# A change to a kernel

A Trainium2 kernel in raw Bass. Each change is traced through the code before it is run; then its result is given, and at the end why.

## The inputs

From the reference program:

~~~python
kernel_name = 'mk_decoder_postln_d2_seqx_r4_7ba8ce'
~~~

The reference program's inputs, by name, type and shape:

~~~text
x: float32 [4, 512, 256]
ctx_1024: float32 [4, 512, 256]
L0_attn_W_el: float32 [256, 24]
L0_attn_b_el: float32 [24]
L0_attn_W_le: float32 [24, 256]
L0_attn_b_le: float32 [256]
L0_xattn_Wq_c: float32 [256, 256]
L0_xattn_bq_c: float32 [256]
L0_xattn_Wk_s: float32 [256, 256]
L0_xattn_bk_s: float32 [256]
L0_xattn_Wv_s: float32 [256, 256]
L0_xattn_bv_s: float32 [256]
L0_xattn_Wq_s: float32 [256, 256]
L0_xattn_bq_s: float32 [256]
L0_xattn_Wk_c: float32 [256, 256]
L0_xattn_bk_c: float32 [256]
L0_xattn_Wv_c: float32 [256, 256]
L0_xattn_bv_c: float32 [256]
L0_xattn_Wg: float32 [256, 512]
L0_xattn_bg: float32 [256]
L0_ffn_combine_weights: float32 [2048, 8]
L0_ffn_top_idx: int32 [512, 8]
L0_ffn_W1: float32 [8, 256, 1024]
L0_ffn_b1: float32 [8, 1024]
L0_ffn_W2: float32 [8, 1024, 256]
L0_ffn_b2: float32 [8, 256]
L1_attn_Wq: float32 [256, 256]
L1_attn_bq: float32 [256]
L1_attn_Wk: float32 [256, 256]
L1_attn_bk: float32 [256]
L1_attn_Wv: float32 [256, 256]
L1_attn_bv: float32 [256]
L1_attn_Wo: float32 [256, 256]
L1_attn_bo: float32 [256]
L1_xattn_Wq: float32 [256, 1024]
L1_xattn_Wk: float32 [256, 1024]
L1_xattn_Wv: float32 [256, 1024]
L1_xattn_Wo: float32 [1024, 256]
L1_xattn_bo: float32 [256]
L1_ffn_gate_weight: float32 [32, 256]
L1_ffn_gate_up_proj: float32 [32, 384, 256]
L1_ffn_down_proj: float32 [32, 256, 192]
~~~

## The kernel

This version passes the check below. Parts that the changes do not touch are left out, as marked.

~~~python
from contextlib import ExitStack
import numpy as np
import concourse.bass as bass
from concourse import mybir
f32, f32r, bf16, i32 = mybir.dt.float32, mybir.dt.float32r, mybir.dt.bfloat16, mybir.dt.int32
ACT = mybir.ActivationFunctionType
ALU = mybir.AluOpType
AX = mybir.AxisListType
P = 128
B, S, D = 4, 512, 256
NT = B * S // P
TB = S // P
DC = D // P
# ... lines 14 to 17 left out
E1, F1, CAP, TOPK = 32, 192, 256, 8
# ... lines 19 to 22 left out
class Signal:
    def __init__(self, kit, name, keys=None, step=1):
        self.sem = kit.ctx.enter_context(kit.nc.semaphore(name))
        self.step, self.at, self.fixed, self.count = step, {}, [], 0
        self.plan(keys or [])
    def plan(self, keys):
        for key in keys:
            assert key not in self.at, key
            self.fixed.append(key)
            self.at[key] = self.step * len(self.fixed)
    def __getitem__(self, key):
        return self.at[key]
    def inc(self, key):
        if self.count == len(self.fixed):
            self.plan([key])
        assert self.fixed[self.count] == key, (self.fixed[self.count], key)
        self.count += 1
        return self.step
# ... lines 41 to 43 left out
        self.full = kit.ctx.enter_context(kit.nc.semaphore(f"bank{n}_full"))
        self.free = kit.ctx.enter_context(kit.nc.semaphore(f"bank{n}_free"))
        self.full_at, self.free_at, self.filled, self.taken = {}, {}, 0, 0
    def use(self, key, takers=1, counted=True):
        before = self.taken
        assert key not in self.full_at, key
        self.filled += counted
        self.full_at[key] = self.filled
        self.taken += takers
        self.free_at[key] = self.taken
        return before
class Kit:
    def __init__(self, nc, ctx, T, out):
        self.nc, self.ctx, self.T, self.out = nc, ctx, T, out
        self.used = {}
        self.bank = [Bank(self, n) for n in range(8)]
        self.own = {e: Signal(self, "own_" + e) for e in ("dve", "act", "pool")}
        self.rows_d = nc.dram_tensor("rows_scratch", (B * S, GW), f32, kind="Internal").ap()
        self.tokens_d = nc.dram_tensor("tokens_scratch", (B * S, D + E1), f32, kind="Internal").ap()
        self.acc_d = [nc.dram_tensor("acc_scratch%d" % z, (B * S + CAP, D), f32, kind="Internal").ap() for z in range(2)]
        self.hop_d = nc.dram_tensor("hop_scratch", (2, 2, H1, 3 * D // H1, S), f32, kind="Internal").ap()
        self.rinv_d = nc.dram_tensor("rinv_scratch", (2, S), f32, kind="Internal").ap()
        self.slot_d = nc.dram_tensor("slot_scratch", (E1 * CAP,), f32, kind="Internal").ap()
        self.X = self.sb("X", [P, NT, D])
        self.ident = self.sb("ident", [P, P])
# ... lines 69 to 73 left out
        self.mhalf = self.sb("mhalf", [P, NT])
        self.idx, self.last_sidx = self.sb("idx", [P, E0 * CT0], i32), self.sb("last_sidx", [P, CT0], i32)
        self.idx_in = Signal(self, "idx_in", ["idx"], step=16)
        self.rows_in, self.sums_in = Signal(self, "rows_in", step=16), Signal(self, "sums_in", step=16)
# ... lines 78 to 80 left out
        self.averaged, self.rooted = Signal(self, "averaged"), Signal(self, "rooted")
        self.tables_in = Signal(self, "tables_in", step=16)
# ... lines 83 to 88 stand in the diff
    def sb(self, name, shape, dt=f32, where=None):
        self.used[name] = self.used.get(name, 0) + 1
        if self.used[name] > 1:
            name += "_use%d" % self.used[name]
        where = self.ctx if where is None else where
        return where.enter_context(self.nc.sbuf_tensor(name, shape, dt))[tuple(slice(None) for _ in shape)]
# ... lines 95 to 106 left out
        kit = Kit(nc, ctx, T, out)
# ... lines 108 to 112 left out
    nc, X = kit.nc, kit.X
    A, V, G, SP = nc.scalar, nc.vector, nc.gpsimd, nc.sync
    own, g_own, averaged, rooted, sums_in = kit.own["dve"], kit.own["pool"], kit.averaged, kit.rooted, kit.quarter_in
# ... lines 116 to 175 left out
    kit.until_mixture, kit.until_gated = ExitStack(), ExitStack()
    def sb(name, shape, dt=f32):
        return kit.sb(name, shape, dt, kit.until_gated)
    def pair(name, shape):
        return kit.pair(name, shape, kit.until_gated)
    kit.stage0 = {"W1": kit.sb("stage1", [P, DC, F0], f32, kit.until_mixture), "W2": kit.sb("stage2", [P, FC0, D], f32, kit.until_mixture)}
    kit.names2 = ("Wk_s", "Wv_s", "Wq_c", "Wq_s", "Wk_c", "Wv_c", "Wg")
    kit.W2 = {n: pair("w_" + n, [P, 2 * DC if n == "Wg" else DC, D]) for n in kit.names2}
    room = [kit.stage0["W1"].rearrange("p c f -> p (c f)"), kit.stage0["W2"].rearrange("p c d -> p (c d)")]
    kit.stage2 = {}
    for n, name in enumerate(kit.names2):
        size = 2 * DC * D if name == "Wg" else DC * D
        kit.stage2[name] = room[n // 4][:, n % 4 * DC * D:n % 4 * DC * D + size].rearrange("p (c d) -> p c d", d=D)
    kit.xp, kit.bq, kit.bgh = pair("xp", [P, DC, S]), sb("bq", [P, 2, DC]), sb("bgh", [P, DC])
    kit.src_high2 = Signal(kit, "src_high", [(k, w) for k in range(B) for w in ("x0", "x1")])
    kit.ctxp, kit.ctxT, kit.bias0 = pair("ctxp", [P, DC, S]), sb("ctxT", [P, DC, S]), sb("bias0", [P, 7, DC])
    kit.staged2 = [Signal(kit, "staged%d" % z, kit.names2[3 * z:3 + 4 * z], step=16) for z in range(2)]
    kit.w_high2, kit.w_low2 = Signal(kit, "w_high", kit.names2), Signal(kit, "w_low", kit.names2)
    kit.ctx_in, kit.ctx_high, kit.ctx_low = Signal(kit, "ctx_in", range(B), step=16), Signal(kit, "ctx_high", range(B)), Signal(kit, "ctx_low", range(B))
    kit.bias_in = Signal(kit, "bias0_in", ["bias0"], step=16)
def spectral(kit):
    nc, T, X, ident, bank = kit.nc, kit.T, kit.X, kit.ident, kit.bank
    PE, A, V, G, SP = nc.tensor, nc.scalar, nc.vector, nc.gpsimd, nc.sync
    summed, stats, mv, veps, rstd, mhalf = kit.summed, kit.stats, kit.mv, kit.veps, kit.rstd, kit.mhalf
    own, g_own = kit.own["dve"], kit.own["pool"]
    before_gated(kit)
    names2, stage, W2, staged2, w_high2, w_low2 = kit.names2, kit.stage2, kit.W2, kit.staged2, kit.w_high2, kit.w_low2
    with ExitStack() as ph:
        def sb(name, shape, dt=f32):
            return kit.sb(name, shape, dt, ph)
        first, fmask, work5 = sb("first", [5, 1024]), sb("fmask", [5, 1024]), sb("work5", [5, 1024])
# ... lines 207 to 213 left out
        xT = [sb("xT%d" % z, [P, DC, S]) for z in range(3)]
# ... lines 215 to 218 left out
        small = [(ident, T["ident"]), (first, bass.AP(T["x"].tensor, 0, [[0, 5], [1, 1024]])), (fmask, T["fmask"]), (fconst, T["fconst"]), (kcols, T["kcols"]),
                 (basis, T["basis"]), (w_el, T["W_el"]), (w_le, T["W_le"]), (b_el, T["b_el"]), (golay, T["golay"]), (sel, T["sel"])]
# ... lines 221 to 238 left out
        def pe():
            def turn(b, key="x"):
                if key == "x":
                    PE.wait_ge(x_in[b].sem, x_in[b]["x"])
                else:
                    PE.wait_ge(normed.sem, normed[b])
                for c in range(DC):
                    n = bank[c].use((key, b))
                    if n:
                        PE.wait_ge(bank[c].free, n)
                    for t in range(TB):
                        m = PE.transpose(bank[c].ap[:, t * P:(t + 1) * P], X[:, b * TB + t, c * P:(c + 1) * P], ident)
                    m.then_inc(bank[c].full, 1)
# ... lines 252 to 288 left out
            def weight(k):
# ... lines 290 to 323 left out
        def act():
# ... lines 325 to 334 left out
            def take_weights(name):
                here, z = stage[name], names2.index(name) // 3 > 0
# ... lines 337 to 348 left out
            A.wait_ge(own.sem, own["count"])
# ... lines 350 to 377 left out
            V.tensor_scalar(first, first, mm1[:, 1:2], mm1[:, 3:4], ALU.add, ALU.mult).then_inc(own.sem, own.inc("first"))
            V.wait_ge(own.sem, own["first"])
# ... lines 380 to 385 left out
            V.tensor_scalar(mm1[:, 6:7], mm1[:, 6:7], 1.0, None, ALU.max).then_inc(own.sem, own.inc("count"))
# ... lines 387 to 497 left out
        kit.added1 = {(k, z): (bank[5 + z].free, bank[5 + z].free_at["y", k]) for k in range(B) for z in range(2)}
        kit.source_taken = [(bank[c].free, bank[c].free_at["next", 0]) for c in range(DC)]
# ... lines 500 to 504 left out
def gated(kit):
    nc, T, X, ident, bank = kit.nc, kit.T, kit.X, kit.ident, kit.bank
    PE, A, V, G, SP = nc.tensor, nc.scalar, nc.vector, nc.gpsimd, nc.sync
    summed, stats, mv, veps, rstd, mhalf = kit.summed, kit.stats, kit.mv, kit.veps, kit.rstd, kit.mhalf
    own, g_own, averaged, rooted = kit.own["dve"], kit.own["pool"], kit.averaged, kit.rooted
    W, ctxp, ctxT, bias0, w_low, ctx_in, ctx_high, ctx_low = kit.W2, kit.ctxp, kit.ctxT, kit.bias0, kit.w_low2, kit.ctx_in, kit.ctx_high, kit.ctx_low
    with ExitStack() as ph:
        def sb(name, shape, dt=f32):
            return kit.sb(name, shape, dt, ph)
# ... lines 514 to 541 left out
        def pe():
# ... lines 543 to 547 left out
            def turn(k):
                PE.wait_ge(kit.normed1.sem, kit.normed1[k])
                for c in range(DC):
                    bk = bank[(Q_BANK, K_BANKS[0])[c]]
                    n = bk.use(("x", k))
                    if n:
                        PE.wait_ge(bk.free, n)
                    for t in range(TB):
                        m = PE.transpose(bk.ap[:, t * P:(t + 1) * P], X[:, k * TB + t, c * P:(c + 1) * P], ident)
                    m.then_inc(bk.full, 1)
# ... lines 558 to 602 left out
            def weigh(k, d, kt):
                tbk = bank[K_BANKS[kt % 2]]
                PE.wait_ge(tbk.free, tbk.free_at["T", k, d, kt])
                for c in range(DC):
                    bk = bank[O_BANKS[c]]
                    if kt == 0:
                        PE.wait_ge(bk.free, bk.use(("O", k, d)))
                        PE.wait_ge(bk.free, bk.free_at["V", k, d, c])
                    m = group(bk.ap, [(cut(Vp[d], slice(None), kt, slice(c * P, (c + 1) * P)), PT[t_buf(k, d, kt)])], kt == 0, kt == TB - 1)
                    if kt == TB - 1:
                        m.then_inc(bk.full, 1)
# ... lines 614 to 912 left out
def mixture(kit):
    nc, T, X, ident, bank = kit.nc, kit.T, kit.X, kit.ident, kit.bank
    PE, A, V, G, SP = nc.tensor, nc.scalar, nc.vector, nc.gpsimd, nc.sync
    own, rows_d, acc_d, idx = kit.own["dve"], kit.rows_d, kit.acc_d[0], kit.idx
    with ExitStack() as ph:
        def sb(name, shape, dt=f32):
            return kit.sb(name, shape, dt, ph)
# ... lines 920 to 958 left out
            def turn(e):
                z = e % 2
                PE.wait_ge(gathered[z].sem, gathered[z][e, CT0 - 1])
                for c in range(DC):
                    PE.wait_ge(bank[c].free, bank[c].use(("rows", e)))
                    for t in range(CT0):
                        m = PE.transpose(bank[c].ap[:, t * P:(t + 1) * P], rows[z][:, t, c * P:(c + 1) * P], ident)
                    m.then_inc(bank[c].full, 1)
# ... lines 967 to 1050 left out
        def dve():
# ... lines 1052 to 1065 left out
            def compare(e, t):
# ... lines 1067 to 1072 left out
                here, col = tok_row[z][:, t * P:(t + 1) * P], tok_col[:, e * CT0 + t:e * CT0 + t + 1]
# ... lines 1074 to 1188 left out
        kit.last_merged = last.free, last.free_at["merge", E0 - 1, CT0 - 1]
        kit.first_added = [(bank[j].free, bank[j].free_at["first", j]) for j in range(TB)]
# ... lines 1191 to 1194 left out
def self_heads(kit):
    nc, T, X, ident, bank = kit.nc, kit.T, kit.X, kit.ident, kit.bank
    PE, A, V, G, SP = nc.tensor, nc.scalar, nc.vector, nc.gpsimd, nc.sync
    summed, stats, mv, veps, rstd, mhalf = kit.summed, kit.stats, kit.mv, kit.veps, kit.rstd, kit.mhalf
    own, g_own, averaged, rooted, hop_d = kit.own["dve"], kit.own["pool"], kit.averaged, kit.rooted, kit.hop_d
    HD, HG = D // H1, 2
# ... lines 1201 to 1203 left out
    STEPS = H1 * TB
    HS, QUARTERS = 4, 4
    SPAN = HS * TB
    ST_LAG = SPAN + 7
    OUT_LAG = ST_LAG + 4
    NHI, NFULL = 4, TB - 1
    END = B * STEPS
    with ExitStack() as ph:
        def sb(name, shape, dt=f32):
            return kit.sb(name, shape, dt, ph)
# ... lines 1214 to 1220 left out
        ST, STp = [sb("ST%d" % z, [P, S]) for z in range(NFULL)], [pair("STp%d" % z, [P, S]) for z in range(NHI)]
# ... lines 1222 to 1229 left out
        cs, xT, part = sb("cs", [P, 2, S]), sb("xT", [P, DC, S]), sb("part", [P, DC, S])
# ... lines 1231 to 1244 left out
        table = kit.tables_in["s4", len(tables) - 1]
# ... lines 1246 to 1248 left out
        low = Signal(kit, "s4_low", [u for u in range(END) if not whole[u]])
# ... lines 1250 to 1261 left out
        based = Signal(kit, "based", [(b, t) for b in range(B) for t in range(TB)])
# ... lines 1263 to 1267 left out
        MAX_BANKS, ST_BANKS, OUT_BANKS, ROW_BANK, SPARE = (bank[0], bank[1]), (bank[2], bank[3]), (bank[4], bank[5]), bank[6], bank[7]
# ... lines 1269 to 1296 left out
        def pe():
# ... lines 1298 to 1302 left out
            def turn(b, c):
                if c == 0:
                    PE.wait_ge(normed.sem, normed[b])
                PE.wait_ge(SPARE.free, SPARE.use(("x1", b, c)))
                for t in range(TB):
                    m = PE.transpose(SPARE.ap[:, t * P:(t + 1) * P], X[:, b * TB + t, c * P:(c + 1) * P], ident)
                m.then_inc(SPARE.full, 1)
# ... lines 1310 to 1346 left out
                    PE.wait_ge(v_zeroed.sem, v_zeroed["V"])
# ... lines 1348 to 1527 left out
        def stack_rows(engine, b, i, n):
            hs = slice(i * HS, (i + 1) * HS)
            for k in range(2):
                first = k * n * HD
                engine.dma_start(plain((rows_q, rows_k)[n][2 * k * HD:2 * (k + 1) * HD, hs]), hop_d[b % 2, n, hs, first:first + 2 * HD].rearrange("h f s -> f h s")).then_inc(stacked[i].sem, stacked[i].step)
        def dve():
# ... lines 1534 to 1545 left out
            for s in range(FIRST, LAST):
# ... lines 1547 to 1604 left out
                            V.wait_ge(v_zeroed.sem, v_zeroed["V"])
# ... lines 1606 to 1610 left out
                for g in range(GROUPS):
                    b = of_batch(s, (g + 1) * HG * TB + OUT_LAG + 2)
                    if b is not None:
                        V.wait_ge(SPARE.full, SPARE.full_at["o", b, g])
                        o = SPARE.ap.rearrange("p (t k x) -> p t k x", t=TB, k=HG)
                        cols = att[:, :, g * HG * HD:(g + 1) * HG * HD].rearrange("p t (k f) -> p t k f", k=HG)
# ... lines 1617 to 1628 left out
                for z in range(2):
                    b = of_finished(s, 8 + z)
                    if b is not None:
                        tiles = (2 * z, 2 * z + 1)
# ... lines 1633 to 1679 left out
                    m.then_inc(v_zeroed.sem, v_zeroed.inc("V"))
                    G.wait_ge(v_zeroed.sem, v_zeroed["V"])
# ... lines 1682 to 1742 left out
        kit.scored = [(ST_BANKS[v % 2].full, ST_BANKS[v % 2].full_at["scores", v]) for v in (END - 2, END - 1)]
        kit.values_read = weighed.sem, weighed[END - 1]
# ... lines 1745 to 1750 stand in the diff
    summed, stats, mv, veps, rstd, mhalf = kit.summed, kit.stats, kit.mv, kit.veps, kit.rstd, kit.mhalf
    own, g_own, averaged, rooted = kit.own["dve"], kit.own["pool"], kit.averaged, kit.rooted
    HD, N, GROUPS, SLOTS = 64, 512, H1 // 2, 4
    MAX_ROW, ROWS = HD, HD + 1
    STEPS = H1 * TB
    ROW_LAG, ST_LAG, OUT_LAG = 4, 7, 10
    NHI, NFULL, NRAW, FOLD = 3, 2, 3, 16
    END = B * STEPS
    LOW_SHARE = False
    with ExitStack() as ph:
        def sb(name, shape, dt=f32):
            return kit.sb(name, shape, dt, ph)
# ... lines 1763 to 1776 left out
        ST, STp = [sb("ST%d" % z, [P, S]) for z in range(NFULL)], [pair("STp%d" % z, [P, S]) for z in range(NHI)]
        V_hi = sb("V_hi", [P, TB, H1, HD + 1], f32r)
# ... lines 1779 to 1784 stand in the diff
        left_normed = Signal(kit, "left_normed", range(TB))
# ... lines 1786 to 1800 left out
        low_by = [("dve" if u % 4 == 3 and LOW_SHARE else "pool") for u in range(END)]
        low = {e: Signal(kit, "s5_low_" + e, [u for u in range(END) if low_by[u] == e]) for e in ("dve", "pool")}
# ... lines 1803 to 1807 left out
        based = Signal(kit, "s5_based", [(b, t) for b in range(B) for t in range(TB)])
        rooted.plan(["left"] + [("s5", b) for b in range(B)])
        averaged.plan([("left", t) for t in range(TB)] + [("s5", b, t) for b in range(B) for t in range(TB)])
        MAX_BANKS, ST_BANKS, OUT_BANKS, ROW_BANK, SPARE = (bank[0], bank[1]), (bank[2], bank[3]), (bank[4], bank[5]), bank[6], bank[7]
# ... lines 1812 to 1821 left out
        OUTS = ((58, 0, 0), (STEPS + 1, 0, 1), (STEPS + 24, 1, 0), (STEPS + 25, 1, 1))
# ... lines 1823 to 1831 stand in the diff
                    m = PE.matmul(out, lhs, rhs, start=n == 0, stop=n == len(seq) - 1)
                return m
            def left_turn(c):
                PE.wait_ge(kit.att_left[0], kit.att_left[1])
                PE.wait_ge(OUT_BANKS[c].free, OUT_BANKS[c].use(("left", c)))
                for t in range(TB):
                    m = PE.transpose(OUT_BANKS[c].ap[:, t * P:(t + 1) * P], left_att[:, t, c * P:(c + 1) * P], ident)
                m.then_inc(OUT_BANKS[c].full, 1)
            def left_outs(z):
                for c in range(DC):
                    PE.wait_ge(OUT_BANKS[c].free, OUT_BANKS[c].free_at["left", c])
                OUT_BANKS[z].use(("left outs", z))
# ... lines 1844 to 1847 left out
            def turn(b, c):
                if c == 0 and b < B - 1:
                    PE.wait_ge(own.sem, own["s4 normed", b, TB - 1])
                elif c == 0:
                    PE.wait_ge(left_normed.sem, left_normed[TB - 1])
                PE.wait_ge(SPARE.free, SPARE.use(("x2", b, c)))
                for t in range(TB):
                    m = PE.transpose(SPARE.ap[:, t * P:(t + 1) * P], X[:, b * TB + t, c * P:(c + 1) * P], ident)
                m.then_inc(SPARE.full, 1)
# ... lines 1857 to 1880 left out
            for s in range(FIRST, LAST):
# ... lines 1882 to 1885 left out
                    PE.wait_ge(v_ones.sem, v_ones["V"])
# ... lines 1887 to 1933 left out
                for c in range(DC):
                    b = of_batch(s, 56 + c - STEPS)
                    if b is not None:
                        turn(b, c)
# ... lines 1938 to 1941 left out
                for r, of in ((3, "q"), (5, "k")):
                    p = of_group(s, r)
                    if p is not None:
                        pair_product(*p, of)
                if s in LEFT_OUTS:
                    left_outs(LEFT_OUTS.index(s))
                for r, n, z in OUTS:
# ... lines 1949 to 1954 stand in the diff
            engine.dma_start(kit.tokens_d[:, 0:D].rearrange("(t p) d -> p t d", p=P)[:, tiles, :], X[:, tiles, :]).then_inc(kit.rows1_in.sem, kit.rows1_in.inc(b))
        def store_sums(engine, b):
            engine.wait_ge(own.sem, own["s5 normed", b, TB - 1])
            tiles = slice(b * TB, (b + 1) * TB)
            engine.dma_start(kit.acc_d[0][0:B * S].rearrange("(t p) d -> p t d", p=P)[:, tiles, :], X[:, tiles, :]).then_inc(kit.sums1_in.sem, kit.sums1_in.inc(b))
        def head_free(engine, b, h):
            u = b * STEPS + (h - SLOTS) * TB + TB - 1
            if u >= 0:
                for v in (u - 1, u):
                    engine.wait_ge(ST_BANKS[v % 2].full, ST_BANKS[v % 2].full_at["scores", v])
        def act():
# ... lines 1966 to 1969 left out
            A.wait_ge(v_ones.sem, v_ones["V"])
            for s in range(FIRST, LAST):
# ... lines 1972 to 2012 left out
                for r, t, n, bk in VALUES:
                    b = of_batch(s, r)
                    if b is not None:
# ... lines 2016 to 2018 left out
                        A.activation(V_hi[:, t, n * 8:(n + 1) * 8, 0:HD], bk.ap.rearrange("p (h f) -> p h f", f=HD), ACT.Copy).then_inc(v_high.sem, v_high.inc((b, t, n)))
                for r, of, half in ((3, "q", 0), (5, "k", 0), (6, "q", 1), (6, "k", 1)):
                    p = of_group(s, r)
                    if p is not None:
                        b, h = p[0], 2 * p[1] + half
                        z, bk = h % SLOTS, SPARE if of == "q" else ROW_BANK
                        ps = bk.ap[half * HD:(half + 1) * HD]
                        A.wait_ge(bk.full, bk.full_at[of, b, h // 2])
                        head_free(A, b, h)
                        if of == "q":
                            A.activation(qs[z][0:HD], ps, ACT.Copy).then_inc(q_high.sem, q_high.inc((b, h)))
# ... lines 2030 to 2039 stand in the diff
                for n, name in enumerate(names):
                    if s == W_LOWS[n]:
                        V.wait_ge(w_high.sem, w_high[name])
                        V.tensor_tensor(W[name][1], stage[n], plain(W[name][0]), ALU.subtract).then_inc(w_low.sem, w_low.inc(name))
                if 0 <= s < END:
                    b, h, j = place(s)
                    bk = MAX_BANKS[s % 2]
# ... lines 2047 to 2049 left out
                    V.tensor_reduce(nmax[:, (h % 2) * TB + j:(h % 2) * TB + j + 1], bk.ap, AX.X, ALU.max, negate=True).then_inc(bk.free, 1)
# ... lines 2051 to 2071 left out
                for r, of, half in ((4, "q", 0), (6, "k", 0), (7, "q", 1), (7, "k", 1)):
                    p = of_group(s, r)
                    if p is not None:
# ... lines 2075 to 2080 left out
                        else:
                            V.wait_ge(k_high.sem, k_high[b, h])
                            V.tensor_tensor(k2[z][0:HD], ps, plain(ks[z][0:HD]), ALU.subtract).then_inc(bk.free, 1)
                u = s - INVERSE_LAG
                if 0 <= u < END and u % TB == 0:
# ... lines 2086 to 2091 left out
                if 0 <= u < END and u % TB == 0:
                    b, h, _ = place(u)
                    V.wait_ge(rinv_in[h % 2].sem, rinv_in[h % 2][b, h])
                    V.wait_ge(OUT_BANKS[h % 2].free, OUT_BANKS[h % 2].free_at["out", b, h])
# ... lines 2096 to 2101 stand in the diff
                        part = summed[:, 2 * z:2 * z + 2, :].rearrange("p t d -> p (t d)")
                        V.wait_ge(SPARE.full, SPARE.full_at["outs", b, n, z])
                        if n:
                            V.wait_ge(SPARE.free, SPARE.free_at["outs", b, 0, z])
                        else:
                            V.wait_ge(based.sem, based[b, 2 * z + 1])
                        V.tensor_tensor(part, SPARE.ap, part, ALU.add).then_inc(SPARE.free, 1)
                for z in range(2):
                    if s == 3 + z:
                        rows = summed[:, 2 * z:2 * z + 2, :].rearrange("p t d -> p (t d)")
                        V.wait_ge(OUT_BANKS[z].full, OUT_BANKS[z].full_at["left outs", z])
                        V.wait_ge(kit.based_left[0], kit.based_left[1])
                        V.tensor_tensor(rows, OUT_BANKS[z].ap, rows, ALU.add).then_inc(OUT_BANKS[z].free, 1)
# ... lines 2115 to 2121 left out
                        V.bn_aggr(mv[:, t, :], stats[:, t, :]).then_inc(averaged.sem, averaged.inc(("left", t)))
                for t in range(TB):
                    if s == 12 + t:
                        V.wait_ge(rooted.sem, rooted["left"])
# ... lines 2126 to 2170 left out
                    G.wait_ge(averaged.sem, averaged["left", TB - 1])
                    G.tensor_scalar(veps, mv[:, :, 1], EPS, None, ALU.add).then_inc(g_own.sem, g_own.inc("left veps"))
                    G.wait_ge(g_own.sem, g_own["left veps"])
                    G.tensor_tensor(rstd, veps, mhalf[:, 0:TB], ALU.pow).then_inc(rooted.sem, rooted.inc("left"))
# ... lines 2175 to 2180 left out
        def sp():
# ... lines 2182 to 2190 left out
            for s in range(FIRST, LAST):
# ... lines 2192 to 2227 left out
                if 0 <= u < END and u % TB == 0:
                    b, h, _ = place(u)
                    z = h % 2
                    SP.wait_ge(rinv_out[z].sem, rinv_out[z][b, h])
# ... lines 2232 to 2238 stand in the diff
        pool()
        sp()
        nc.all_engine_barrier()
def routed(kit):
    nc, T, X, ident, bank = kit.nc, kit.T, kit.X, kit.ident, kit.bank
    PE, A, V, G, SP = nc.tensor, nc.scalar, nc.vector, nc.gpsimd, nc.sync
    own, g_own, tokens_d, acc_d, slot_d = kit.own["dve"], kit.own["pool"], kit.tokens_d, kit.acc_d, kit.slot_d
    rows_in, gw, tri, ramp, token1, diag = kit.rows1_in, kit.gw, kit.tri, kit.ramp, kit.token1, kit.diag
    table = kit.route_in[len(kit.route_tables) - 1]
    with ExitStack() as ph:
        def sb(name, shape, dt=f32, where=ph):
            return kit.sb(name, shape, dt, where)
# ... lines 2251 to 2257 left out
        rows, RT = many(RB, "rows1_", [P, CT1, D + E1]), many(2, "RT", [P, DC, CAP])
        act_a, act_b = many(2, "act_a", [P, CAP]), many(2, "act_b", [FB, CAP])
        h_a, h_b, res = many(2, "h_a", [P, CAP]), many(2, "h_b", [FB, CAP]), many(2, "res", [P, CT1, D])
        w_in = [Signal(kit, "w1_in%d" % z, [(e, n) for e in range(z, E1, WB) for n in range(3)], step=16) for z in range(WB)]
        gathered = [Signal(kit, "gathered1_%d" % z, [(e, t) for e in range(z, E1, RB) for t in range(CT1)], step=16) for z in range(RB)]
        stored = [Signal(kit, "stored1_%d" % z, [(e, t) for e in range(z, E1, 2) for t in range(CT1)], step=16) for z in range(2)]
        silu = Signal(kit, "silu")
        def load(e):
            w = e % WB
# ... lines 2267 to 2283 stand in the diff
        hot_v = Signal(kit, "hot_v", range(4))
        slots_out = Signal(kit, "slots_out", range(4), step=16)
        slots_in = Signal(kit, "slots_in", range(4), step=16)
        def every(ap, n):
            return bass.AP(ap.tensor, ap.offset, [*ap.ap, [0, n]])
        def along(ap):
            return bass.AP(ap.tensor, ap.offset, [ap.ap[0], [0, NT], [0, 8], [1, 16]])
# ... lines 2291 to 2323 stand in the diff
                PE.wait_ge(hot_a.sem, hot_a[g])
                PE.wait_ge(hot_v.sem, hot_v[g])
                for t in range(NT):
                    m = PE.matmul(bank[1 + z].ap[:, 0:P], A_[z][:, t, :, :].rearrange("p e j -> p (e j)"), BV[z][:, t, :], start=t == 0, stop=t == NT - 1)
# ... lines 2328 to 2347 stand in the diff
                A.wait_ge(hot_b.sem, hot_b[g])
                if g > 1:
                    A.wait_ge(bank[1 + z].full, bank[1 + z].full_at["slots", g - 2])
# ... lines 2351 to 2375 stand in the diff
            V.wait_ge(kit.route_in.sem, table)
            for g in range(4):
                e8, z = slice(g * 8, g * 8 + 8), g % 2
# ... lines 2379 to 2381 left out
                V.tensor_tensor(B_[z], every(lo[:, :, e8], 16), along(ramp[:, 16:32]), ALU.is_equal).then_inc(hot_b.sem, hot_b.inc(g))
                if g > 1:
                    agree(g - 1)
# ... lines 2385 to 2412 stand in the diff
            V.wait_ge(own.sem, own["kept exp"])
            V.tensor_reduce(cols[:, 1, :], weight, AX.X, ALU.add).then_inc(own.sem, own.inc("exp sum"))
            V.wait_ge(own.sem, own["exp sum"])
            V.reciprocal(cols[:, 2, :], cols[:, 1, :]).then_inc(own.sem, own.inc("exp inverse"))
            V.wait_ge(own.sem, own["exp inverse"])
            V.tensor_tensor(weight, weight, every(cols[:, 2, :], E1), ALU.mult).then_inc(own.sem, own.inc("weight"))
        def agree(g):
            bk = bank[1 + g % 2]
            on = bass.AP(diag.tensor, diag.offset, [diag.ap[0], [1, 8], [0, 16]])
# ... lines 2422 to 2426 left out
        def addresses(g):
            here = slice(g * 16, (g + 1) * 16)
            V.wait_ge(bank[7].full, bank[7].full_at["table", g])
            V.tensor_copy(slot_n[:, g, :], bank[7].ap[:, 0:16]).then_inc(bank[7].free, 1)
            V.wait_ge(bank[7].free, bank[7].free_at["table", g])
            V.tensor_scalar(gidx[:, here], slot_n[:, g, :], -1.0, 0.0, ALU.add, ALU.max).then_inc(own.sem, own.inc(("gidx", g)))
            V.tensor_scalar(empty[:, g, :], slot_n[:, g, :], 0.5, None, ALU.is_lt).then_inc(own.sem, own.inc(("empty", g)))
            V.wait_ge(own.sem, own["empty", g])
            spare_row = bass.AP(token1.tensor, token1.offset, [token1.ap[0], [0, 8], [1, CT1]])
            pairs = empty[:, g, :].rearrange("p (e t) -> p e t", t=CT1)
            V.scalar_tensor_tensor(pairs, spare_row, float(B * S), pairs, ALU.add, ALU.mult).then_inc(own.sem, own.inc(("spare rows", g)))
# ... lines 2438 to 2443 stand in the diff
            SP.dma_start(tokens_d[:, D:].rearrange("(t p) e -> p t e", p=P), weight).then_inc(rows_in.sem, rows_in.inc("weight"))
# ... lines 2445 to 2449 left out
        def e_pe():
            def turn(e):
                z, y = e % RB, e % 2
                PE.wait_ge(gathered[z].sem, gathered[z][e, CT1 - 1])
                PE.wait_ge(bank[y].free, bank[y].use(("rows1", e)))
                for c in range(DC):
                    for t in range(CT1):
                        m = PE.transpose(bank[y].ap[:, c * CAP + t * P:c * CAP + (t + 1) * P], rows[z][:, t, c * P:(c + 1) * P], ident)
                m.then_inc(bank[y].full, 1)
# ... lines 2459 to 2540 left out
            G.wait_ge(rows_in.sem, rows_in["weight"])
# ... lines 2542 to 2574 left out
def constants():
# ... lines 2576 to 2608 left out
    tri = np.stack([np.triu(np.ones((P, P))), np.ones((P, P))], 1).astype(mybir.dt.np(bf16))
# ... lines 2610 to 2653 left out
def kernel(**inputs):
# ... lines 2655 to 2658 left out
    T = {k: nc.dram_tensor("in_" + k, v.shape, mybir.dt.from_np(v.dtype), kind="ExternalInput").ap() for k, v in arrays.items()}
# ... lines 2660 to 2663 left out
~~~

## The check

Each version is built for the chip and then run in the instruction-level simulator with its race detector on. The run must end, and the outputs must be finite and agree with the reference within bounds. A version can fail by a data race, a semaphore race, a deadlock, NaN or inf, wrong values, a read of memory that it has not written, or a refusal by the build. The simulator fills memory that was never written with NaN and refuses most reads of bytes that still belong to an earlier tile. The race detector takes semaphore waits and drains, with what follows from them, as order. Queue order serves between TensorE's matmuls and transposes, except in the row-tile case below; on another engine it does not order a compute instruction's write after an earlier compute instruction's read, whatever the distance. It also counts as data races, when nothing orders them, two engines on one PSUM bank and 32-partition quadrant, reads included; two matmuls from different row tiles of one tiling mode into one bank and quadrant; and two Pool instructions in which different Q7 cores both read or both write the same 16 partitions, the cores being counted from each operand's start partition. A wait on an engine's compute instruction covers its earlier compute instructions. Most reads of SBUF or PSUM bytes last written under another tensor's name are refused, padding included.

## Change 1, to the kernel above

~~~diff
--- before.py
+++ after.py
@@ -83,6 +83,7 @@
         self.gw, self.tri = self.sb("gw", [P, DC, E1]), self.sb("tri", [P, 2, P], bf16)
         self.ramp, self.token1, self.diag = self.sb("ramp", [P, 32]), self.sb("token1", [P, NT]), self.sb("diag", [P, 8])
         self.route_tables = tuple((d, T[n]) for d, n in ((self.gw, "gw"), (self.tri, "tri"), (self.ramp, "ramp"), (self.token1, "token1"), (self.diag, "diag")))
+        self.marks = self.sb("marks16", [P, NT, E1], bf16)
         self.route_in = Signal(self, "route_in", range(len(self.route_tables)), step=16)
         self.zeros_in = Signal(self, "zeros_in", ["zeros"], step=16)
         self.sums1_in, self.rows1_in = Signal(self, "sums1_in", range(B), step=16), Signal(self, "rows1_in", [*range(B), "weight"], step=16)
@@ -1745,6 +1746,19 @@
         kit.left = att, attT, Wo
         kit.att_left = att_done.sem, att_done[B - 1, GROUPS - 1]
         kit.based_left = based.sem, based[B - 1, TB - 1]
+def choose(kit, b):
+    V, own, marked = kit.nc.vector, kit.own["dve"], kit.marked
+    here = slice(b * TB, (b + 1) * TB)
+    for t in range(NT)[here]:
+        m = V.max(kit.top[:, t, :], kit.L[:, t, :])
+    m.then_inc(own.sem, own.inc(("top", b)))
+    V.wait_ge(own.sem, own["top", b])
+    for t in range(NT)[here]:
+        m = V.match_replace(kit.left_over[:, t % TB, :], kit.top[:, t, :], kit.L[:, t, :], -3e38)
+    m.then_inc(own.sem, own.inc(("left", b)))
+    V.wait_ge(own.sem, own["left", b])
+    V.tensor_tensor(kit.marks[:, here, :], kit.left_over, kit.L[:, here, :], ALU.not_equal).then_inc(marked.sem, marked.inc(b))
+    V.wait_ge(marked.sem, marked[b])
 def cross_heads(kit):
     nc, T, X, ident, bank = kit.nc, kit.T, kit.X, kit.ident, kit.bank
     PE, A, V, G, SP = nc.tensor, nc.scalar, nc.vector, nc.gpsimd, nc.sync
@@ -1779,6 +1793,11 @@
         srcp, ctxp = pair("srcp", [P, DC, S]), pair("ctxp", [P, DC, S])
         qs, ks = ([sb("%s%d" % (n, z), [P, S], f32r) for z in range(SLOTS)] for n in ("qs", "ks"))
         q2, k2 = ([sb("%s_%d" % (n, z), [ROWS, S], f32r) for z in range(SLOTS)] for n in ("q2", "k2"))
+        dead = X[:, 0:TB, :].rearrange("p t d -> p (t d)")
+        kit.L = dead[:, 0:NT * E1].rearrange("p (t e) -> p t e", e=E1)
+        kit.top = dead[:, 512:512 + NT * 8].rearrange("p (t k) -> p t k", k=8)
+        kit.left_over = dead[:, 640:640 + TB * E1].rearrange("p (t e) -> p t e", e=E1)
+        kit.marked = Signal(kit, "marked", range(B))
         rinv_d = kit.rinv_d
         left_att, left_attT, left_Wo = kit.left
         staged = {n: Signal(kit, "staged_" + n, ["in"], step=16) for n in names}
@@ -1823,9 +1842,34 @@
         RAW_LAG, INVERSE_LAG, RINV_OUT_LAG, RINV_LAG, ATT_LAG = 15, 17, 19, 21, 24
         W_LOWS, LEFT_TURNS, LEFT_OUTS = (-9, -9, -1), (-10, -9), (-2, -1)
         FIRST, LAST = -STEPS + 40, END + 46
+        ROUTED = ((END + OUT_LAG, (0, 1)), (END + 26, (2,)))
+        CHOSEN = ((END + 21, 0), (END + 22, 1))
+        def logit_bank(b):
+            return OUT_BANKS[b % 2]
+        def turned_bank(b, c):
+            return (MAX_BANKS, ST_BANKS)[b % 2][c]
         def nth(b, h):
             return b * H1 + h
         def pe():
+            def logits(batches):
+                PE.wait_ge(based.sem, based[B - 1, TB - 1])
+                PE.wait_ge(kit.route_in.sem, kit.route_in[len(kit.route_tables) - 1])
+                for b in batches:
+                    for c in range(DC):
+                        bk = turned_bank(b, c)
+                        PE.wait_ge(bk.free, bk.use(("x3", b, c)))
+                        for t in range(TB):
+                            m = PE.transpose(bk.ap[:, t * P:(t + 1) * P], X[:, b * TB + t, c * P:(c + 1) * P], ident)
+                        m.then_inc(bk.full, 1)
+                for b in batches:
+                    bk = logit_bank(b)
+                    PE.wait_ge(bk.free, bk.use(("logits", b)))
+                    for c in range(DC):
+                        PE.wait_ge(turned_bank(b, c).free, turned_bank(b, c).free_at["x3", b, c])
+                    for t in range(TB):
+                        for c in range(DC):
+                            m = PE.matmul(bk.ap[:, t * E1:(t + 1) * E1], ST[c][:, t * P:(t + 1) * P], kit.gw[:, c, :], start=c == 0, stop=c == DC - 1)
+                    m.then_inc(bk.full, 1)
             def group(out, pairs):
                 seq = terms(pairs)
                 for n, (lhs, rhs) in enumerate(seq):
@@ -1949,6 +1993,9 @@
                     b = of_batch(s, r)
                     if b is not None:
                         outs(b, n, z)
+                for at, batches in ROUTED:
+                    if s == at:
+                        logits(batches)
         def store_rows(engine, b):
             engine.wait_ge(own.sem, own["s5 normed", b, TB - 1])
             tiles = slice(b * TB, (b + 1) * TB)
@@ -2030,10 +2077,23 @@
                         else:
                             A.activation(ks[z][0:HD], ps, ACT.Copy).then_inc(k_high.sem, k_high.inc((b, h)))
                 b = of_batch(s, STEPS + 44)
-                if b is not None:
+                if b is not None and b + 1 < B:
                     store_sums(A, b)
-                    if b + 1 < B:
-                        store_rows(A, b)
+                    store_rows(A, b)
+                for at, batches in ROUTED:
+                    if s == at:
+                        for b in batches:
+                            for c in range(DC):
+                                A.wait_ge(low[low_by[END - DC + c]].sem, low[low_by[END - DC + c]][END - DC + c])
+                                if b:
+                                    A.wait_ge(logit_bank(b - 1).full, logit_bank(b - 1).full_at["logits", b - 1])
+                                A.wait_ge(turned_bank(b, c).full, turned_bank(b, c).full_at["x3", b, c])
+                                A.activation(ST[c], turned_bank(b, c).ap, ACT.Copy).then_inc(turned_bank(b, c).free, 1)
+                        for b in batches:
+                            A.wait_ge(kit.rows1_in.sem, kit.rows1_in[0])
+                            A.wait_ge(kit.sums1_in.sem, kit.sums1_in[0])
+                            A.wait_ge(logit_bank(b).full, logit_bank(b).full_at["logits", b])
+                            A.activation(kit.L[:, b * TB:(b + 1) * TB, :].rearrange("p t e -> p (t e)"), logit_bank(b).ap[:, 0:TB * E1], ACT.Copy).then_inc(logit_bank(b).free, 1)
         def dve():
             V.memset(plain(V_hi[:, :, :, HD:]), 1.0).then_inc(v_ones.sem, v_ones.inc("V"))
             for s in range(FIRST, LAST):
@@ -2096,6 +2156,10 @@
                     if b and h % 8 == 0:
                         V.wait_ge(SPARE.full, SPARE.full_at["outs", b - 1, h // 8, 1])
                     V.tensor_tensor(attT[h % 2 * HD:(h % 2 + 1) * HD, h // 2, :], raw[nth(b, h) % NRAW][0:HD], rinv[h % 2], ALU.mult).then_inc(att_done.sem, att_done.inc((b, h)))
+                for at, b in CHOSEN:
+                    if s == at:
+                        V.wait_ge(logit_bank(b).free, logit_bank(b).free_at["logits", b])
+                        choose(kit, b)
                 for r, n, z in OUTS:
                     b = of_batch(s, r)
                     if b is not None:
@@ -2232,7 +2296,6 @@
                     if b or h > 1:
                         SP.wait_ge(att_done.sem, att_done[(b, h - 2) if h > 1 else (b - 1, h - 2 + H1)])
                     SP.dma_start(rinv[z], bass.AP(rinv_d.tensor, z * S, [[0, HD], [1, S]])).then_inc(rinv_in[z].sem, rinv_in[z].inc((b, h)))
-            store_rows(SP, B - 1)
         pe()
         dve()
         act()
@@ -2267,17 +2330,16 @@
             for n, (dst, src) in enumerate(((Wgu[w], T["Wgu"][e]), (Wda[w], T["Wdn"][e, 0:P]), (Wdb[w], T["Wdn"][e, P:F1]))):
                 SP.dma_start(dst, src).then_inc(w_in[w].sem, w_in[w].inc((e, n)))
         TE = [P, NT, E1]
-        xT = [sb("xT%d" % z, [P, DC, S]) for z in range(2)]
-        L, shifted, left, weight, offset = (sb(n, TE) for n in ("L", "shifted", "left", "weight", "offset"))
-        top, cols = sb("top", [P, NT, 8]), sb("cols", [P, 3, NT])
-        marks16 = sb("marks16", TE, bf16)
+        xT, XBANKS, LBANK = sb("xT", [P, DC, S]), (bank[4], bank[5]), bank[6]
+        L, marks16, marked = kit.L, kit.marks, kit.marked
+        shifted, weight, offset = (sb(n, TE) for n in ("shifted", "weight", "offset"))
+        cols = sb("cols", [P, 3, NT])
         spot, hi, lo = sb("spot", TE, i32), sb("place_hi", TE, i32), sb("place_lo", TE, i32)
         A_ = [sb("A%d" % z, [P, NT, 8, 16], f32r) for z in range(2)]
         B_ = [sb("B%d" % z, [P, NT, 8, 16]) for z in range(2)]
         BV = [sb("BV%d" % z, [P, NT, P], f32r) for z in range(2)]
         cross, slots = sb("cross", [P, 8, 16]), sb("slots", [P, 4, 16])
         slot_rows, slot_n, empty = sb("slot_rows", [16, 4, P]), sb("slot_n", [P, 4, 16]), sb("empty", [P, 4, 16])
-        marked = Signal(kit, "marked", range(B))
         expd = Signal(kit, "route_exp", ["exp"])
         hot_a = Signal(kit, "hot_a", range(4))
         hot_b = Signal(kit, "hot_b", range(4))
@@ -2291,33 +2353,22 @@
         def of(b):
             return slice(b * TB, (b + 1) * TB)
         def pe():
-            def turn(b):
-                for c in range(DC):
-                    bk = bank[4 * (b % 2) + c]
-                    PE.wait_ge(bk.free, bk.use(("x3", b)))
-                    for t in range(TB):
-                        m = PE.transpose(bk.ap[:, t * P:(t + 1) * P], X[:, b * TB + t, c * P:(c + 1) * P], ident)
-                    m.then_inc(bk.full, 1)
-            PE.wait_ge(kit.route_in.sem, table)
-            turn(0)
-            for b in range(B):
-                if b + 1 < B:
-                    turn(b + 1)
-                lbk = bank[2 + 4 * (b % 2)]
-                PE.wait_ge(lbk.free, lbk.use(("logits", b)))
-                for c in range(DC):
-                    PE.wait_ge(bank[4 * (b % 2) + c].free, bank[4 * (b % 2) + c].free_at["x3", b])
+            for c in range(DC):
+                PE.wait_ge(XBANKS[c].free, XBANKS[c].use("x3"))
                 for t in range(TB):
-                    for c in range(DC):
-                        m = PE.matmul(lbk.ap[:, t * E1:(t + 1) * E1], xT[b % 2][:, c, t * P:(t + 1) * P], gw[:, c, :], start=c == 0, stop=c == DC - 1)
-                m.then_inc(lbk.full, 1)
-            PE.wait_ge(bank[0].free, bank[0].use("upto"))
-            PE.wait_ge(marked.sem, marked[B - 1])
-            PE.matmul(bank[0].ap, tri[:, 0, :], marks16.rearrange("p t e -> p (t e)"), start=True, stop=False)
-            for t in range(NT - 1):
-                to_later = bass.AP(marks16.tensor, marks16.offset + t * E1, [marks16.ap[0], [0, NT - 1 - t], [1, E1]])
-                m = PE.matmul(bank[0].ap[:, (t + 1) * E1:], tri[:, 1, :], to_later, start=False, stop=t == NT - 2)
-            m.then_inc(bank[0].full, 1)
+                    m = PE.transpose(XBANKS[c].ap[:, t * P:(t + 1) * P], X[:, (B - 1) * TB + t, c * P:(c + 1) * P], ident)
+                m.then_inc(XBANKS[c].full, 1)
+            count(0)
+            count(1)
+            PE.wait_ge(LBANK.free, LBANK.use("logits"))
+            for c in range(DC):
+                PE.wait_ge(XBANKS[c].free, XBANKS[c].free_at["x3"])
+            for t in range(TB):
+                for c in range(DC):
+                    m = PE.matmul(LBANK.ap[:, t * E1:(t + 1) * E1], xT[:, c, t * P:(t + 1) * P], gw[:, c, :], start=c == 0, stop=c == DC - 1)
+            m.then_inc(LBANK.full, 1)
+            count(2)
+            count(3)
             for g in range(4):
                 z = g % 2
                 PE.wait_ge(bank[1 + z].free, bank[1 + z].use(("slots", g)))
@@ -2328,20 +2379,24 @@
                 m.then_inc(bank[1 + z].full, 1)
                 if g:
                     slot_table(g - 1)
+        def count(b):
+            if b == 0:
+                PE.wait_ge(bank[3].free, bank[3].use("upto"))
+            PE.wait_ge(marked.sem, marked[b])
+            m = PE.matmul(bank[3].ap[:, b * TB * E1:(b + 1) * TB * E1], tri[:, 0, :], marks16[:, of(b), :].rearrange("p t e -> p (t e)"), start=b == 0, stop=False)
+            for t in range(NT - 1)[of(b)]:
+                for first, end in (((1, TB), (TB, NT)) if t == 0 else ((t + 1, NT),)):
+                    to_later = bass.AP(marks16.tensor, marks16.offset + t * E1, [marks16.ap[0], [0, end - first], [1, E1]])
+                    m = PE.matmul(bank[3].ap[:, first * E1:end * E1], tri[:, 1, :], to_later, start=False, stop=t == NT - 2)
+            if b == B - 1:
+                m.then_inc(bank[3].full, 1)
         def slot_table(g):
             PE.wait_ge(slots_in.sem, slots_in[g])
             PE.wait_ge(bank[7].free, bank[7].use(("table", g)))
             PE.transpose(bank[7].ap[:, 0:16], slot_rows[:, g, :], ident[0:16, 0:16]).then_inc(bank[7].full, 1)
         def act():
-            for b in range(B):
-                bk = bank[4 * (b % 2)]
-                A.wait_ge(bk.full, bk.full_at["x3", b])
-                if b > 1:
-                    lbk = bank[2 + 4 * (b % 2)]
-                    A.wait_ge(lbk.full, lbk.full_at["logits", b - 2])
-                A.activation(xT[b % 2][:, 0, :], bk.ap, ACT.Copy).then_inc(bk.free, 1)
-            A.wait_ge(own.sem, own["shifted"])
-            A.activation(shifted, shifted, ACT.Exp).then_inc(expd.sem, expd.inc("exp"))
+            A.wait_ge(XBANKS[0].full, XBANKS[0].full_at["x3"])
+            A.activation(xT[:, 0, :], XBANKS[0].ap, ACT.Copy).then_inc(XBANKS[0].free, 1)
             A.wait_ge(kit.route_in.sem, table)
             for g in range(4):
                 z = g % 2
@@ -2351,25 +2406,22 @@
                 for t in range(NT):
                     m = A.activation(BV[z][:, t, :], B_[z][:, t, :, :].rearrange("p e j -> p (e j)"), ACT.Copy, scale=token1[:, t:t + 1])
                 m.then_inc(hot_v.sem, hot_v.inc(g))
+                if g == 0:
+                    A.wait_ge(own.sem, own["shifted"])
+                    A.activation(shifted, shifted, ACT.Exp).then_inc(expd.sem, expd.inc("exp"))
         def dve():
-            for b in range(B):
-                bk = bank[4 * (b % 2) + 1]
-                V.wait_ge(bk.full, bk.full_at["x3", b])
-                if b > 1:
-                    lbk = bank[2 + 4 * (b % 2)]
-                    V.wait_ge(lbk.full, lbk.full_at["logits", b - 2])
-                V.tensor_copy(xT[b % 2][:, 1, :], bk.ap).then_inc(bk.free, 1)
-                if b:
-                    choose(b - 1)
-            choose(B - 1)
+            V.wait_ge(XBANKS[1].full, XBANKS[1].full_at["x3"])
+            V.tensor_copy(xT[:, 1, :], XBANKS[1].ap).then_inc(XBANKS[1].free, 1)
+            choose(kit, 2)
+            V.wait_ge(LBANK.full, LBANK.full_at["logits"])
+            V.tensor_copy(L[:, of(B - 1), :].rearrange("p t e -> p (t e)"), LBANK.ap[:, 0:TB * E1]).then_inc(LBANK.free, 1)
+            V.wait_ge(LBANK.free, LBANK.free_at["logits"])
+            choose(kit, B - 1)
             V.tensor_scalar(offset, marks16, -4096.0, 4096.0 + 15.0, ALU.mult, ALU.add).then_inc(own.sem, own.inc("offset"))
-            V.tensor_reduce(cols[:, 0, :], L, AX.X, ALU.max).then_inc(own.sem, own.inc("largest"))
-            V.wait_ge(own.sem, own["largest"])
-            V.tensor_tensor(shifted, L, every(cols[:, 0, :], E1), ALU.subtract).then_inc(own.sem, own.inc("shifted"))
             V.wait_ge(own.sem, own["offset"])
-            V.wait_ge(bank[0].full, bank[0].full_at["upto"])
-            V.tensor_tensor(spot.rearrange("p t e -> p (t e)"), bank[0].ap, offset.rearrange("p t e -> p (t e)"), ALU.add).then_inc(bank[0].free, 1)
-            V.wait_ge(bank[0].free, bank[0].free_at["upto"])
+            V.wait_ge(bank[3].full, bank[3].full_at["upto"])
+            V.tensor_tensor(spot.rearrange("p t e -> p (t e)"), bank[3].ap, offset.rearrange("p t e -> p (t e)"), ALU.add).then_inc(bank[3].free, 1)
+            V.wait_ge(bank[3].free, bank[3].free_at["upto"])
             V.tensor_scalar(lo, spot, 15, None, ALU.bitwise_and).then_inc(own.sem, own.inc("low bits"))
             V.tensor_scalar(hi, spot, 4, None, ALU.arith_shift_right).then_inc(own.sem, own.inc("high bits"))
             V.wait_ge(own.sem, own["low bits"])
@@ -2385,28 +2437,16 @@
                 V.wait_ge(own.sem, own["high bits"])
                 V.tensor_tensor(A_[z], every(hi[:, :, e8], 16), along(ramp[:, 0:16]), ALU.is_equal).then_inc(hot_a.sem, hot_a.inc(g))
                 if g == 0:
-                    weigh()
+                    V.tensor_reduce(cols[:, 0, :], L, AX.X, ALU.max).then_inc(own.sem, own.inc("largest"))
+                    V.wait_ge(own.sem, own["largest"])
+                    V.tensor_tensor(shifted, L, every(cols[:, 0, :], E1), ALU.subtract).then_inc(own.sem, own.inc("shifted"))
                 if g == 1:
                     agree(0)
+                    weigh()
                 if g > 1:
                     addresses(g - 2)
             agree(3)
             addresses(2)
-        def choose(b):
-            lbk = bank[2 + 4 * (b % 2)]
-            V.wait_ge(lbk.full, lbk.full_at["logits", b])
-            V.tensor_copy(L[:, of(b), :].rearrange("p t e -> p (t e)"), lbk.ap[:, 0:TB * E1]).then_inc(lbk.free, 1)
-            V.wait_ge(lbk.free, lbk.free_at["logits", b])
-            for t in range(NT)[of(b)]:
-                m = V.max(top[:, t, :], L[:, t, :])
-            m.then_inc(own.sem, own.inc(("top", b)))
-            V.wait_ge(own.sem, own["top", b])
-            for t in range(NT)[of(b)]:
-                m = V.match_replace(left[:, t, :], top[:, t, :], L[:, t, :], -3e38)
-            m.then_inc(own.sem, own.inc(("left", b)))
-            V.wait_ge(own.sem, own["left", b])
-            V.tensor_tensor(marks16[:, of(b), :], left[:, of(b), :], L[:, of(b), :], ALU.not_equal).then_inc(marked.sem, marked.inc(b))
-            V.wait_ge(marked.sem, marked[b])
         def weigh():
             V.wait_ge(expd.sem, expd["exp"])
             V.tensor_tensor(weight, shifted, marks16, ALU.mult).then_inc(own.sem, own.inc("kept exp"))
@@ -2438,6 +2478,9 @@
             V.wait_ge(own.sem, own["spare rows", g])
             V.scalar_tensor_tensor(sidx[:, here], slot_n[:, g, :], -1.0, empty[:, g, :], ALU.add, ALU.add).then_inc(own.sem, own.inc(("sidx", g)))
         def sp():
+            tiles = of(B - 1)
+            SP.dma_start(tokens_d[:, 0:D].rearrange("(t p) d -> p t d", p=P)[:, tiles, :], X[:, tiles, :]).then_inc(rows_in.sem, rows_in.inc(B - 1))
+            SP.dma_start(kit.acc_d[0][0:B * S].rearrange("(t p) d -> p t d", p=P)[:, tiles, :], X[:, tiles, :]).then_inc(kit.sums1_in.sem, kit.sums1_in.inc(B - 1))
             for e in range(WB):
                 load(e)
             SP.wait_ge(own.sem, own["weight"])
~~~

### Trace

1. The diff, hunk by hunk.
 - `Kit.__init__`: `marks16`, bf16 [P,16,32], becomes resident (1 KiB per partition).
 - New `choose(kit, b)`: DVE reads `kit.L`, writes `kit.top`, `kit.left_over`, `kit.marks`, increments `own` and `marked`.
 - `cross_heads` setup: `kit.L`, `kit.top`, `kit.left_over` become views of `X[:, 0:TB, :]`; `kit.marked` is made here.
 - `cross_heads` PE: `logits(batches)` at `END + OUT_LAG` for 0 and 1, `END + 26` for 2, on MAX_BANKS, ST_BANKS and OUT_BANKS.
 - ACT: batch 3's stores go; the transposed banks go to `ST[c]`, the logits to `kit.L`, with waits on `rows1_in[0]` and `sums1_in[0]`.
 - DVE: `choose` for 0 and 1 at END+21 and END+22. SP: `store_rows(SP, B - 1)` goes.
 - `routed`: only batch 3 is turned (banks 4, 5, 6); `count(b)` accumulates in bank 3; exp, `weigh` and the largest-value reduce move; SP stores batch 3's rows and sums.

2. Sizes of the views. `dead` holds TB*D = 4*256 = 1024 floats. L takes 0..511 (16*32), top 512..639 (16*8), left_over 640..767 (4*32). They are disjoint, in bounds and all under the name `X`, which is written before. The resident marks are 1 KiB in phases whose totals cannot be formed from the printed lines.

3. Step numbers. `V_hi[:, t, n * 8:(n + 1) * 8, 0:HD]` and `OUTS` with n of 0 and 1 give H1 = 16, so STEPS = 64 and END = 256. ROUTED fires at s = 266 and 282, CHOSEN at 277 and 278. LAST = 302 covers all of them.

4. Can the PE/ACT exchange at s = 266 lock? PE turns batch 0 into banks 0 and 1, batch 1 into banks 2 and 3, then waits for `free_at["x3", 0, c]`. ACT copies batch 0 into ST[0], ST[1]; for batch 1 it first waits `logit_bank(0).full`. PE issues logits 0 once batch 0's copies are done, ACT then copies batch 1, and PE issues logits 1. At 282 batch 2 waits for logits 1 and reuses OUT_BANKS[0], freed by ACT's copy of logits 0. PE's wait on `based[B - 1, TB - 1]` is for bases which DVE's batch 3 outs already need at s = 192+58 = 250. No cycle appears.

5. Are the last uses of ST over? ACT waits for `low` of 254 and 255 before overwriting ST[0] and ST[1]; those are the printed subtracting readers. Other readers of ST are left out.

6. Does PE read a normalised X for batch 2 at 282? It has no direct wait on `own["s5 normed", 2, ...]`. The wait on batch 3's bases, which are put into the shared `summed`, would imply it if base 3 waits for batch 2's normalisation; those lines are left out.

7. The new write to batch 0's rows of X. Its earlier readers are PE's transposes and two DMAs, `store_rows(A, 0)` and `store_sums(A, 0)`. PE's reads are covered by the wait on `logit_bank(b).full`, since matmuls complete in order. The DMAs are to be covered by `A.wait_ge(kit.rows1_in.sem, kit.rows1_in[0])` and the twin on `sums1_in`. Does a value of 16 mean that batch 0's DMA has finished?

8. `rows1_in` is `Signal(self, "rows1_in", [*range(B), "weight"], step=16)`: one semaphore, with [0] = 16, [1] = 32, [2] = 48. ACT issues the stores at `of_batch(s, STEPS + 44)`: b = 0 at s = 108, b = 1 at 172, b = 2 at 236. The wait is met at s = 266, after all three were issued.
 Before a store the only wait is `engine.wait_ge(own.sem, own["s5 normed", b, TB - 1])`, a DVE result that comes from no store. No printed line waits for store 0 before store 1 or 2 is issued. So 48 increments from three mutually unordered DMAs can arrive, and the wait asks for 16. Store 1 alone, or parts of 1 and 2, can meet it.

9. Could the common ACT queue order the completions? The Trainium skill's DMA page says completion is not FIFO per issuing engine, and that with two DMAs in flight on one semaphore a wait can pass on the later one's increments; it asks for one semaphore per in-flight slot. For the increments of these stores the check takes only waits and drains, with what follows from them, as order. The long gap of 158 steps makes a real mishap unlikely but is not an order. The same holds for `sums1_in[0]`. The earlier form printed no wait on an intermediate value of `rows1_in`: `rows_in["weight"]` is the full count. This one stands as a fault: a wait which different increments can meet, with a write to X behind it that is then unordered against batch 0's DMA reads.

10. `choose` in itself. `top`, then `left`, then `marked` are each waited for before the next read. `left_over` is reused by batch 1 after `V.wait_ge(marked.sem, marked[b])`, so the overwrite follows the read. Batches 0 and 1 wait for `logit_bank(b).free`. `choose(kit, 2)` in `routed` has no such wait, but ACT's copy lies before `nc.all_engine_barrier()`. Closed by that barrier.

11. `count`. The first matmul covers columns 0..127 of bank 3 with start=True. For t = 0 the cut at TB gives columns 32..127, whose bits are set and accumulate, and 128..511, whose bits are clear and are overwritten. For t = 1 columns 64..511 all accumulate. `count(1)` adds its triangle to columns 128..255, set by then. `range(15)[of(3)]` gives 12, 13, 14, and stop falls on t = 14. Each `marked[b]` is waited for, so the sums are the earlier ones.

12. `routed` order. PE does `count(0)` and `count(1)` on marks from the previous phase, then batch 3's logits; `count(2)` waits for DVE's `choose(kit, 2)`, which waits for nothing of PE after the copy of bank 5. ACT's Exp comes after hot_v[0] and waits for `shifted`, which DVE makes at g = 0 after hot_a[0]; `weigh` at g = 1 waits for the exp. No cycle. SP's two batch 3 stores follow the barrier, where X is final, and the full counts 80 and 64 are kept. DVE writes L only in batch 0's rows, away from tiles 12..15 which the stores read.

13. Weighing. The certain flaw on the printed lines is that of steps 8 and 9: ACT waits for 16 on semaphores to which three unordered DMAs have been issued. It is met at s = 266 on every schedule. The overwriting of X with no order against store 0's read follows from the same wait and would be the data-race form of it; the wait itself is judged first. Values look right otherwise. The forecast is a semaphore race, with a left-out wait between the stores as the main way to a pass.

Verdict before the run: it fails with a semaphore race (chance of passing: 22 in 100).

### Result

The version failed with a semaphore race.

~~~text
SemaphoreRace: Activation (I-19642) waits for semaphore $135 rows1_in >= 16, which can be met by Activation (I-18270) (incremented it to 16) and also by Activation (I-19428) (incremented it to 48): on hardware the wait may pass after either.
~~~

## Trying a fix

Steps 7 to 9 found this fault: I-19642 is the Activation wait for rows1_in >= 16, I-18270 reaches 16 and I-19428 reaches 48. The wait must count all three issued stores, so `[B - 2]`, 48, is needed; the `sums1_in` twin needs the same.

~~~diff
--- before.py
+++ after.py
@@ -2091,6 +2091,6 @@
                                 A.activation(ST[c], turned_bank(b, c).ap, ACT.Copy).then_inc(turned_bank(b, c).free, 1)
                         for b in batches:
-                            A.wait_ge(kit.rows1_in.sem, kit.rows1_in[0])
-                            A.wait_ge(kit.sums1_in.sem, kit.sums1_in[0])
+                            A.wait_ge(kit.rows1_in.sem, kit.rows1_in[B - 2])
+                            A.wait_ge(kit.sums1_in.sem, kit.sums1_in[B - 2])
                             A.wait_ge(logit_bank(b).full, logit_bank(b).full_at["logits", b])
                             A.activation(kit.L[:, b * TB:(b + 1) * TB, :].rearrange("p t e -> p (t e)"), logit_bank(b).ap[:, 0:TB * E1], ACT.Copy).then_inc(logit_bank(b).free, 1)
~~~

Both waits become 48, which needs every increment of stores 0 to 2. ACT issues the last at s = 236, before s = 266, so no deadlock arises. Batch 3's stores and the weight come after the barrier and thus after the wait. No space or semaphore count changes. The remaining risk is a second fault hidden by the first, likely a left-out reader of ST or of batch 0's X. Chance of passing: 80 in 100.

The patched version passed the check.

The pass confirms that waiting for 48 on both semaphores clears the reported race and that no second fault shows; the patched version was not run on a chip. The patch cures the fault, since 48 needs all three stores. It gives up a possible overlap: the copy into `kit.L` overwrites only batch 0's rows, yet now also waits for stores 1 and 2. No run tested the `sums1_in` line alone.

## Why change 1 failed

The deciding rule is in the message and in the Trainium skill's DMA page: DMAs in flight on one semaphore can fill an earlier one's count. A chip could be harmed, as store 0 might still read the tiles of X being overwritten; the 158-step gap makes that unlikely but does not rule it out, and nothing was run on a chip. Before the change the stores shared the semaphore too, but the printed wait, `rows_in["weight"]`, takes the full 80.

The trace in hindsight. The forecast was right. Steps 8 and 9 decided it.

Step 5 is false in "the printed subtracting readers": no printed line subtracts ST or increments `low`; the subtractions printed in `cross_heads` write W and `k2`. Step 4 misdates a need: at s = 250 (z = 0) DVE waits only for `based[3, 1]`, and `based[3, 3]` is waited for by z = 1 at s = 192 + 65 = 257. That is still before 266, so its conclusion stands. Step 1 says that ACT's batch 3 stores go, but ACT issued only `store_sums` for batch 3; the rows were stored by SP.

Step 6 rested on left-out lines, and step 3 inferred H1 = 16 without its definition. The patched version keeps the ST waits and batch 2's indirect order unchanged, so the check raises neither doubt. The data race of step 13 was reported by neither run; the patched waits also put the write to X after store 0's reads.

To carry over. When a change adds a wait on a semaphore shared by several DMAs, look at every increment that its value does not count. Each must be ordered after the wait, or after the increments that the wait counts; where neither holds, count it too or give that DMA its own semaphore.
